# Attention pass: granularity of the second image's row loads and of the semaphores that track saved value slots

A Trainium2 kernel in raw Bass, reviewed for correctness before it was run.

## The reference

~~~python
import numpy as np
import jax
import jax.numpy as jnp
def _softmax(x, axis=-1):
    return jax.nn.softmax(x, axis=axis)
def _gelu(x):
    return jax.nn.gelu(x, approximate=True)
def _silu(x):
    return jax.nn.silu(x)
def _sigmoid(x):
    return jax.nn.sigmoid(x)
def _layernorm(x, axis=-1, eps=1e-05):
    m = jnp.mean(x, axis=axis, keepdims=True)
    v = jnp.var(x, axis=axis, keepdims=True)
    return (x - m) / jnp.sqrt(v + eps)
def _scatter_add(tgt, idx, src, axis=0):
    return tgt.at[idx].add(src)
def _segment_sum(src, seg, n):
    return jax.ops.segment_sum(src, seg, n)
kernel_name = 'mk_conv_preact_d2_conv_nhwc192_r2_d35baf'
def setup_inputs(seed: int=0):
    np.random.seed(seed)
    _w = jnp.asarray
    def _rec_inputs():
        import jax
        import jax.numpy as jnp
        _gk = jax.random.key(seed)
        x = -0.0002221 + 1 * jax.random.normal(jax.random.fold_in(_gk, 1), (2, 128, 128, 96), jnp.float32)
        return x
    x = _rec_inputs()
    def _L0_conv_setup():
        import jax, jax.numpy as jnp
        import numpy as np
        DN = ('NHWC', 'HWIO', 'NHWC')
        def _mdta(x, w_qkv, b_qkv, w_dw, b_dw, temperature, w_out, b_out):
            B, H, W, C = x.shape
            heads = temperature.shape[1]
            c = C // heads
            qkv = jax.lax.conv_general_dilated(x, w_qkv, (1, 1), 'SAME', dimension_numbers=DN) + b_qkv
            qkv = jax.lax.conv_general_dilated(qkv, w_dw, (1, 1), 'SAME', dimension_numbers=DN, feature_group_count=3 * C) + b_dw
            q, k, v = jnp.split(qkv, 3, axis=-1)
            def to_heads(t):
                return t.reshape(B, H * W, heads, c).transpose(0, 2, 3, 1)
            q, k, v = (to_heads(q), to_heads(k), to_heads(v))
            q = q / jnp.maximum(jnp.linalg.norm(q, axis=-1, keepdims=True), 1e-12)
            k = k / jnp.maximum(jnp.linalg.norm(k, axis=-1, keepdims=True), 1e-12)
            attn = jnp.einsum('bhcn,bhdn->bhcd', q, k) * temperature
            attn = jax.nn.softmax(attn, axis=-1)
            out = jnp.einsum('bhcd,bhdn->bhcn', attn, v)
            out = out.transpose(0, 3, 1, 2).reshape(B, H, W, C)
            out = jax.lax.conv_general_dilated(out, w_out, (1, 1), 'SAME', dimension_numbers=DN) + b_out
            return out
        key = jax.random.key(seed)
        ks = jax.random.split(key, 5)
        B, H, W, C = (2, 128, 128, 96)
        heads = 4
        x = jax.random.normal(ks[0], (B, H, W, C), dtype=jnp.float32)
        w_qkv = jax.random.normal(ks[1], (1, 1, C, 3 * C), dtype=jnp.float32) * 0.05
        b_qkv = jnp.zeros((3 * C,), dtype=jnp.float32)
        w_dw = jax.random.normal(ks[2], (3, 3, 1, 3 * C), dtype=jnp.float32) * 0.05
        b_dw = jnp.zeros((3 * C,), dtype=jnp.float32)
        temperature = jnp.ones((1, heads, 1, 1), dtype=jnp.float32)
        w_out = jax.random.normal(ks[3], (1, 1, C, C), dtype=jnp.float32) * 0.05
        b_out = jnp.zeros((C,), dtype=jnp.float32)
        return {'x': x, 'w_qkv': w_qkv, 'b_qkv': b_qkv, 'w_dw': w_dw, 'b_dw': b_dw, 'temperature': temperature, 'w_out': w_out, 'b_out': b_out}
    _L0_conv_all = _L0_conv_setup()
    _L0_conv_in = {k: v for k, v in _L0_conv_all.items() if k in ('w_qkv', 'b_qkv', 'w_dw', 'b_dw', 'temperature', 'w_out', 'b_out')}
    del _L0_conv_all
    def _L1_conv_setup():
        import jax, jax.numpy as jnp
        import numpy as np
        G = 16
        K = 3
        key = jax.random.key(seed)
        feature = jax.random.normal(key, (2, 64, 96, 96), dtype=jnp.float32)
        return {'feature': feature}
    _L1_conv_all = _L1_conv_setup()
    _L1_conv_in = {k: v for k, v in _L1_conv_all.items() if k in ()}
    del _L1_conv_all
    return {'x': x, 'L0_conv_w_qkv': _L0_conv_in['w_qkv'], 'L0_conv_b_qkv': _L0_conv_in['b_qkv'], 'L0_conv_w_dw': _L0_conv_in['w_dw'], 'L0_conv_b_dw': _L0_conv_in['b_dw'], 'L0_conv_temperature': _L0_conv_in['temperature'], 'L0_conv_w_out': _L0_conv_in['w_out'], 'L0_conv_b_out': _L0_conv_in['b_out']}
def reference(x, L0_conv_w_qkv, L0_conv_b_qkv, L0_conv_w_dw, L0_conv_b_dw, L0_conv_temperature, L0_conv_w_out, L0_conv_b_out):
    import jax
    import jax.numpy as jnp
    def _L0_conv_ref(x, w_qkv, b_qkv, w_dw, b_dw, temperature, w_out, b_out):
        import jax, jax.numpy as jnp
        import numpy as np
        DN = ('NHWC', 'HWIO', 'NHWC')
        def _mdta(x, w_qkv, b_qkv, w_dw, b_dw, temperature, w_out, b_out):
            B, H, W, C = x.shape
            heads = temperature.shape[1]
            c = C // heads
            qkv = jax.lax.conv_general_dilated(x, w_qkv, (1, 1), 'SAME', dimension_numbers=DN) + b_qkv
            qkv = jax.lax.conv_general_dilated(qkv, w_dw, (1, 1), 'SAME', dimension_numbers=DN, feature_group_count=3 * C) + b_dw
            q, k, v = jnp.split(qkv, 3, axis=-1)
            def to_heads(t):
                return t.reshape(B, H * W, heads, c).transpose(0, 2, 3, 1)
            q, k, v = (to_heads(q), to_heads(k), to_heads(v))
            q = q / jnp.maximum(jnp.linalg.norm(q, axis=-1, keepdims=True), 1e-12)
            k = k / jnp.maximum(jnp.linalg.norm(k, axis=-1, keepdims=True), 1e-12)
            attn = jnp.einsum('bhcn,bhdn->bhcd', q, k) * temperature
            attn = jax.nn.softmax(attn, axis=-1)
            out = jnp.einsum('bhcd,bhdn->bhcn', attn, v)
            out = out.transpose(0, 3, 1, 2).reshape(B, H, W, C)
            out = jax.lax.conv_general_dilated(out, w_out, (1, 1), 'SAME', dimension_numbers=DN) + b_out
            return out
        return _mdta(x, w_qkv, b_qkv, w_dw, b_dw, temperature, w_out, b_out)
    def _L1_conv_ref(feature):
        import jax, jax.numpy as jnp
        import numpy as np
        G = 16
        K = 3
        B, C, H, W = feature.shape
        Cg = C // G
        Hm, Wm = (H - K + 1, W - K + 1)
        L = Hm * Wm
        slices = [feature[:, :, ki:ki + Hm, kj:kj + Wm] for ki in range(K) for kj in range(K)]
        patches = jnp.stack(slices, axis=2)
        motif = patches.reshape(B, G, Cg * 9, L).reshape(B, G, 9, Cg, L)
        gram = jnp.einsum('bgjcl,bgjdl->bgjcd', motif, motif)
        sq = jnp.einsum('bgjcl,bgjcl->bgjc', motif, motif)
        d2 = sq[..., :, None] + sq[..., None, :] - 2.0 * gram
        eye = jnp.eye(Cg, dtype=bool)
        d2 = jnp.where(eye, jnp.inf, d2)
        nn_idx = jnp.argmin(d2, axis=-1)
        u_max = jnp.max(nn_idx, axis=-1)
        c_max = jnp.sum(nn_idx == u_max[..., None], axis=-1).astype(feature.dtype)
        motif_nn = jnp.take_along_axis(motif, u_max[..., None, None], axis=3)
        term = jnp.floor(motif * motif_nn * c_max[..., None, None] / Cg)
        batch_mask = (jnp.arange(B) != 0).astype(feature.dtype).reshape(B, 1, 1, 1, 1)
        out_ser = motif * batch_mask + term
        ser2 = out_ser.reshape(B, G, 9 * Cg, L).reshape(B, G, Cg, 9, Hm, Wm)
        out = jnp.zeros((B, G, Cg, H, W), feature.dtype)
        for k in range(K * K):
            ki, kj = (k // K, k % K)
            out = out.at[:, :, :, ki:ki + Hm, kj:kj + Wm].add(ser2[:, :, :, k])
        return out.reshape(B, C, H, W)
    def _gn(v, G=32, eps=1e-05):
        B_, H_, W_, C_ = v.shape
        g = v.reshape(B_, H_, W_, G, C_ // G)
        m = jnp.mean(g, axis=(1, 2, 4), keepdims=True)
        s = jnp.var(g, axis=(1, 2, 4), keepdims=True)
        return ((g - m) / jnp.sqrt(s + eps)).reshape(v.shape)
    def _ln_c(v, eps=1e-06):
        m = jnp.mean(v, axis=-1, keepdims=True)
        s = jnp.var(v, axis=-1, keepdims=True)
        return (v - m) / jnp.sqrt(s + eps)
    def _ln_t(v, eps=1e-05):
        m = jnp.mean(v, axis=-1, keepdims=True)
        s = jnp.var(v, axis=-1, keepdims=True)
        return (v - m) / jnp.sqrt(s + eps)
    def _to_tokens(v):
        B_, H_, W_, C_ = v.shape
        return v.reshape(B_, H_ * W_, C_)
    def _from_tokens(t, like):
        return t.reshape(like.shape)
    x = x + _L0_conv_ref(_gn(x), L0_conv_w_qkv, L0_conv_b_qkv, L0_conv_w_dw, L0_conv_b_dw, L0_conv_temperature, L0_conv_w_out, L0_conv_b_out)
    x = x + _L1_conv_ref(_gn(x))
    return x
_drawn_inputs = setup_inputs
def setup_inputs(seed=0):
    import zlib
    import numpy as np
    out = dict(_drawn_inputs(seed))
    spreads = {'L0_conv_b_qkv': (0.0, 0.289),
     'L0_conv_b_dw': (0.0, 0.1),
     'L0_conv_temperature': (1.0, 0.6),
     'L0_conv_b_out': (0.0, 0.1)}
    factors = {}
    for name, (base, spread) in spreads.items():
        noise = np.random.default_rng([zlib.crc32(name.encode()), seed]).standard_normal(out[name].shape)
        drawn = base * np.exp(spread * noise) if base else spread * noise
        out[name] = jnp.asarray(drawn.astype(out[name].dtype))
    for name, factor in factors.items():
        out[name] = (out[name] * factor).astype(out[name].dtype)
    return out
~~~

## The kernel before

This version passed the check below.

Parts that the change does not touch are left out, as marked.

~~~python
from contextlib import ExitStack
import concourse.bass as bass
from concourse import mybir
ALU = mybir.AluOpType
ACT = mybir.ActivationFunctionType
X = mybir.AxisListType.X
F32 = mybir.dt.float32
F16 = mybir.dt.float16
BF16 = mybir.dt.bfloat16
I32 = mybir.dt.int32
U32 = mybir.dt.uint32
P = 128
B, H, W, C = 2, 128, 128, 96
HEADS = 4
HC = C // HEADS
CV = C + 1
GN = 32
GC = C // GN
TAPS = [(dy, dx) for dy in range(3) for dx in range(3)]
WSCALE = 1024.0
PLANE = W * C
MG = 16
MC = 8
KK = 9
MR = MC * KK
HM, WM = W - 2, C - 2
ROUND = 1.5 * 2.0 ** 23
BIG = 1.0e30
TWO_ONES = 0x3C003C00
PADW = W + 2
XCR = C + 6
QROWS = 32
NQ = H // QROWS
CK = 3 * MC
CW = 5 * CK
HH = C // 2
SLOTS = 12
SLOT = 8 * PADW
WV = C + 64
V_TERMS = ((0, 2, ALU.subtract), (1, 2, ALU.add), (2, 1, ALU.subtract), (3, 1, ALU.subtract))
SLAB = 16
SLABS = H // SLAB
AHEAD_ROWS = 33
# ... lines 44 to 89 left out
def group_stats_root(nc, act, k, ps, mom, summed, rooted):
    act.wait_ge(summed, 2)
    nc.scalar.activation(mom[:, 1, :], ps[:, 1, :], ACT.Sqrt, bias=k["eps"][:, 0:1]).then_inc(rooted, 1)
def channel_moments(nc, dve, c, k, part, mom, mom_c, ps, ps_col, sems):
    group_stats(nc, dve, c, k["stats"], k["dev"], part, ps, mom, sems["stat_ready"], sems["stat_summed"],
                sems["stat_rooted"])
    c.then_wait(nc.vector.tensor_copy(mom_c[0:1].rearrange("p m (g j) -> p m g j", j=GC),
                                      mom[0:1].unsqueeze(3).to_broadcast([1, 2, GN, GC])))
    dve.sem_inc(sems["mom_row"], 1)
    dve.wait_ge(sems["mom_col"], 1)
    nc.vector.tensor_scalar(k["mom_t"][:, 0:1], ps_col[0:C, 0:1], -1.0, None, ALU.mult)
    c.then_wait(nc.vector.tensor_copy(k["mom_t"][:, 1:2], ps_col[0:C, 1:2]))
    dve.sem_inc(sems["mom_col"], 1)
def channel_moments_sums(nc, pe, k, part, mom_c, ps, ps_col, sems):
    group_stats_sums(nc, pe, k, part, ps, sems["stat_ready"], sems["stat_summed"])
    pe.wait_ge(sems["mom_row"], 1)
    for j in range(2):
        last = nc.tensor.matmul(ps_col[0:C, j:j + 1], mom_c[0:1, j, :], k["ident"][0:1, 0:1], start=True, stop=True)
    last.then_inc(sems["mom_col"], 1)
STACKS, STACKS_C = 4, 9
def stack_weights(eng, hi, lo, wa, wb, sem):
# ... lines 111 to 119 left out
def prepare(nc, k, ins, x, img, att_sems):
    BLOCK = 4 * C
    with ExitStack() as ctx:
        sb = lambda n, s, d: ctx.enter_context(nc.sbuf_tensor(n, s, d))
        psum = lambda n: ctx.enter_context(nc.psum_tensor(n, [P, 512], F32))
        sem = lambda n: ctx.enter_context(nc.semaphore(n))
# ... lines 126 to 153 left out
        IDENT, COMBINED, DIAG = 2, 6, 7
# ... lines 155 to 276 left out
                nc.scalar.activation(taps[:, :, 3 * i:3 * i + 3], dw_t[:, 0:2, u:KK:3], ACT.Copy, scale=WSCALE)
                nc.scalar.activation(k["taps_v"][:, 3 * i:3 * i + 3], dw_t[:, 2, u:KK:3], ACT.Copy, scale=WSCALE)
            nc.scalar.activation(w_t[:].rearrange("p h c -> p (h c)"), ps_t[0:C, 0:2 * CV], ACT.Copy).then_inc(made, 1)
            act.wait_ge(made, 2)
            act.wait_ge(zeroed, COMBINED)
            for t in range(12):
                last = nc.scalar.activation(diag_w[:, 0, t, :], k["ident"][0:C, 0:C], ACT.Identity,
                                            scale=taps[:, 0, t:t + 1])
                if t % 4 == 3:
                    last.then_inc(diag_a, 1)
            for j in range(6):
                h, g = divmod(j, 3)
                at = (slice(None), slice(4 * g, 4 * g + 4), slice(C * h, C * h + C))
                act.wait_ge(folded, j + 1)
                product = ps_w[j][0:CV, 0:BLOCK].rearrange("p (t o) -> p t o", o=C)
                nc.scalar.activation(wqk_hi[at], product, ACT.Copy)
                nc.scalar.activation(w_32[at], product, ACT.Copy).then_inc(rounded, 1)
            act.wait_ge(split, 6)
            stack_rest(act, wqk_hi, wqk_lo, k["wc"], stacked_c)
            group_stats_root(nc, act, k, sums, mom, att_sems["stat_summed"], att_sems["stat_rooted"])
        @block.tensor
        def _(pe):
            pe.wait_ge(zeroed, IDENT)
            pe.wait_ge(made, 1)
            rows = lambda n: k["ident"][0:n, 0:n]
            for h in range(3):
                of = w_aug[:, 2 * C:3 * C] if h == 2 else w_qk[:, C * h:C * h + C]
                nc.tensor.transpose(ps_t[0:C, CV * h:CV * h + CV], of, rows(CV))
            for h in range(3):
                of = dw[:, 2 * C:3 * C] if h == 2 else dw_qk[:, C * h:C * h + C]
                last = nc.tensor.transpose(dw_t[:, h, :], of, rows(KK + 1))
            last.then_inc(turned, 1)
            pe.wait_ge(made, 2)
            for j in range(6):
                h, g = divmod(j, 3)
                if h == 0:
                    pe.wait_ge(diag_a, g + 1)
                else:
                    pe.wait_ge(zeroed, DIAG)
                last = nc.tensor.matmul(ps_w[j][0:CV, 0:BLOCK], w_t[:, h, :],
                                        diag_w[:, h, 4 * g:4 * g + 4, :].rearrange("p t o -> p (t o)"), start=True,
                                        stop=(g != 1), skip_group_check=True)
                if g == 1:
                    for i in range(2):
                        last = nc.tensor.matmul(ps_w[j][0:CV, 3 * C * i:3 * C * i + C], last_c[:, :],
                                                b_mid[:, i, C * h:C * h + C], start=False, stop=True,
                                                skip_group_check=True)
                last.then_inc(folded, 1)
            channel_moments_sums(nc, pe, k, part, mom_c, sums, ps_col, att_sems)
ATT_SEMS = ("stat_ready", "stat_summed", "stat_rooted", "a_dve", "padded", "ones_in", "turned", "normed", "v0_made",
            "v_made", "hi_done", "lo_done", "mom_row", "mom_col", "conv_done", "s_made", "t_made", "d_made", "y_made",
            "qk_hi", "qk_lo", "gram_done", "gram_out", "att", "att_pe", "att_act", "wf_split", "pivot_in", "pivot_out",
            "outs", "o_s", "o_t", "o_a", "evac") \
    + ("rows_ready0", "rows_ready1", "parts_in0", "parts_in1", "parts_in2", "saved0", "saved1", "saved2",
       "dup_in0", "dup_in1", "dup_in2")
def attention(nc, b, k, x, img, shared, v_dram, x1_rows, x1_out, sems):
    UNITS = H // 4
    PAIRS = H // 2
    MOVES = 5
    AHEAD = 3
    RELOADS = 3
    AGAIN = list(range(16, UNITS - SLOTS)) + list(range(16))
    ORDER = list(range(24, UNITS)) + list(range(UNITS - SLOTS, 24)) + AGAIN
    CHUNKS = (3, 2, 0, 1)
    STRETCHES = ((0, 8), (8, 14), (14, 22), (22, UNITS))
    slot_out = [ORDER[n % SLOTS] % SLOTS for n in range(UNITS)]
    C2 = 2 * C
    with ExitStack() as ctx:
        sb = lambda n, s, d: ctx.enter_context(nc.sbuf_tensor(f"{n}{b}", s, d))
        psum = lambda n, s: ctx.enter_context(nc.psum_tensor(f"{n}{b}", s, F32))
        xa = shared[:, 0:SLOTS * SLOT].rearrange("p (s i x) -> p s i x", s=SLOTS, i=8)
        xb = sb("xb", [P, SLOTS, 8, PADW], F16)
        xc = sb("xc", [XCR, SLOTS, 8, PADW], F16)
        z = sb("z", [C, 18, W], F32)
        vt = sb("vt", [C, 2, 8, W], F32)
        low = sb("low", [C, 3, 8, PADW], F16)
        part = sb("part", [P, GN], F32)
        mom_t = k["mom_t"]
        side = sb("side", [P, 2, 2, C2], F32)
        td = sb("td", [P, 2, 2, C2], F32)
        y = sb("y_s", [P, 2, 2, C2], F32)
        qk = sb("qk", [P, 4, 2, 2 * C2], F16)
        gram = sb("gram", [C, 2, C2], F32)
        g_sum = sb("g_sum", [C, 2, C], F32)
        diag = sb("diag", [C, 2, C], F32)
        inv = sb("inv", [C, 3, 2], F32)
        sc = sb("sc", [HH, 2, HH], F32)
        small = sb("small", [HH, 5, 2], F32)
        probs = sb("probs", [HH, 2, C], F32)
        mix = sb("mix", [C, C], F32)
        dev_w = (y[:].rearrange("p s r o -> p (s r o)")[:, 0:20 * GN]
                 .rearrange("p (a g e) -> p a g e", a=2, g=GN))
        wfa, wfb = sb("wfa", [P, 12, C], F16), sb("wfb", [P, 12, C], F16)
        wfc = sb("wfc", [XCR, 4, C], F16)
        ps = [psum(f"ps_a{j}_", [P, 2, 512]) for j in range(2)]
        ps_g = psum("ps_g", [P, 512])
        ps_f = psum("ps_s", [P, 512])
        ps_s = ps_f[:, 0:2 * GN].rearrange("p (a g) -> p a g", g=GN)
        ps_w = psum("ps_w", [P, 2, 512])
        (stat_ready, stat_summed, stat_rooted, dve_own, padded, ones_in, turned, normed, v0_made, v_made, hi_done,
         lo_done, mom_row, mom_col, conv_done, s_made, t_made, d_made, y_made, qk_hi, qk_lo, gram_done, gram_out, att,
         att_pe, att_act, wf_split, pivot_in, pivot_out, outs, o_s, o_t, o_a, evac) = (sems[n] for n in ATT_SEMS[:34])
        rows_ready = [sems[f"rows_ready{j}"] for j in range(2)]
        parts_in = [sems[f"parts_in{j}"] for j in range(3)]
        dup_in = [sems[f"dup_in{j}"] for j in range(3)]
        saved = [sems[f"saved{j}"] for j in range(3)]
        spreads = [len(range(j, UNITS, 3)) for j in range(3)]
        in_slot = lambda t, s: t[:, s].rearrange("p i x -> p (i x)")
        flat = lambda t, u: in_slot(t, u % SLOTS)
        dram = lambda t, u: t[:, SLOT * u:SLOT * u + SLOT]
        def reloads_seen(m):
            r = (UNITS + m) % 3
            return 16 * MOVES * spreads[r] + 16 * RELOADS * (len(range(r, UNITS + m, 3)) - spreads[r])
        LINES = (1, 2, 0, 3)
        wide = (ps[1][:, 0, :], ps[1][:, 1, :], ps_w[:, 0, :], ps_w[:, 1, :])
        rest = (ps[0][:, 0, :], ps[0][:, 1, :], ps_g[:, :], ps_f[:, :])
        taps_of = lambda bank: bank[:, 0:3 * C].rearrange("p (t o) -> p t o", o=C)
        tail_of = lambda bank: bank[:, 3 * C:4 * C]
        PARTS = ((3, 32, 0, 32), (2, 32, 2, 32), (0, 32, 4, 32), (1, 16, 6, 16), (1, 16, 8, 16))
        rows_of = lambda u: slice(0 if u == 0 else 4 * u + 1, min(4 * u + 5, H))
        block = ctx.enter_context(nc.Block())
        @block.sync
        def _(sp):
            def load_stretch(j):
                if b == 0:
                    return
                if j >= 2:
                    sp.wait_ge(turned, STRETCHES[j - 2][1] + 1)
                rows = slice(rows_of(STRETCHES[j][0]).start, rows_of(STRETCHES[j][1] - 1).stop)
                sp.dma_start(img[:, rows, :], x[b][:, rows, :]).then_inc(rows_ready[j % 2], 16)
            def spread(u):
                sp.wait_ge(lo_done, u + 1)
                lo = lambda c, d: low[32 * c:32 * c + 32, u % 3].rearrange("p i x -> p (i x)")[:, d:SLOT]
                done = parts_in[u % 3]
                sp.dma_start(flat(xa, u)[C:P], lo(0, 0)).then_inc(done, 16)
                sp.dma_start(flat(xb, u)[C:P], lo(1, 0)).then_inc(done, 16)
                for dx in range(3):
                    sp.dma_start(flat(xc, u)[32 * dx:32 * dx + 32, 0:SLOT - dx], lo(2, dx)).then_inc(done, 16)
            def save(u):
                sp.wait_ge(parts_in[u % 3], 16 * MOVES * (u // 3 + 1))
                sp.wait_ge(dup_in[u % 3], 16 * (u // 3 + 1))
                for t, d, n in ((xa, v_dram[0], P), (xb, v_dram[1], P), (xc, v_dram[2], C)):
                    sp.dma_start(dram(d, u), flat(t, u)[0:n]).then_inc(saved[u // 8], 16)
            def reload(m):
                u, slot, done = AGAIN[m], slot_out[m], parts_in[(UNITS + m) % 3]
                sp.wait_ge(outs, 2 * m + 2)
                sp.wait_ge(done, reloads_seen(m))
                for t, d, n in ((xa, v_dram[0], P), (xb, v_dram[1], P), (xc, v_dram[2], C)):
                    sp.dma_start(in_slot(t, slot)[0:n], dram(d, u)).then_inc(done, 16)
            sp.dma_start(xc[C:XCR].rearrange("p s i x -> p s (i x)"),
                         k["ones_v"][:, :].unsqueeze(1).to_broadcast([6, SLOTS, SLOT])).then_inc(ones_in, 16)
            sp.wait_ge(padded, 2)
            for u in range(AHEAD):
                spread(u)
            load_stretch(1)
            for u in range(UNITS):
                if u == 2:
                    load_stretch(2)
                if u == 8:
                    load_stretch(3)
                if u + AHEAD < UNITS:
                    spread(u + AHEAD)
                if u < UNITS - SLOTS:
                    save(u)
            def store(j):
                q = CHUNKS[j]
                sp.wait_ge(evac, (j + 1) * (QROWS // 4))
                rows = slice(QROWS * q, QROWS * q + QROWS)
                sp.dma_start(x1_rows[:, QROWS * C * q:QROWS * C * (q + 1)],
                             img[:, rows, :].rearrange("p a c -> p (a c)")).then_inc(x1_out, 16)
            for m in range(len(AGAIN)):
                reload(m)
                if m % 8 == 7 and b == 0:
                    store(m // 8)
            if b == 0:
                for j in range(len(AGAIN) // 8, NQ):
                    store(j)
        @block.gpsimd
        def _(pool):
            nc.gpsimd.memset(z[:, 0, :], 0.0).then_inc(padded, 1)
            nc.gpsimd.memset(xc[0:C, :, 7, W:PADW], 0.0)
            for col in (0, W + 1):
                nc.gpsimd.memset(xa[0:C, :, :, col:col + 1], 0.0)
                last = nc.gpsimd.memset(low[:, :, :, col:col + 1], 0.0)
            last.then_inc(padded, 1)
            def v_terms(u, which):
                at, out = 4 * (u % 4), vt[:, u % 2].rearrange("p (j i) x -> p i j x", i=4)
                row = lambda d: z[:, at + d:at + d + 3:2, :]
                if 0 in which:
                    if u == UNITS - 1:
                        nc.gpsimd.memset(z[:, at + 5, :], 0.0).then_inc(padded, 1)
                        pool.wait_ge(padded, 3)
                    pool.wait_ge(normed, u + 2)
                    if u >= 2:
                        pool.wait_ge(lo_done, u - 1)
                for i, (p_, q_, op) in enumerate(V_TERMS):
                    if i in which:
                        last = nc.gpsimd.tensor_tensor(out[:, i], row(p_), row(q_), op)
                if 3 in which:
                    last.then_inc(v_made, 1)
            def even_sum(n):
                pool.wait_ge(s_made, n + 1)
                if n >= 2:
                    pool.wait_ge(y_made, n - 1)
                nc.gpsimd.tensor_tensor(td[:, n % 2, 0], side[:, n % 2, 0], side[:, n % 2, 1], ALU.add
                                        ).then_inc(t_made, 1)
            pool.wait_ge(padded, 2)
            for u in range(1, AHEAD + 1):
                v_terms(u, range(4))
            nc.gpsimd.memset(probs[:], 0.0)
            for n in range(PAIRS):
                even_sum(n)
                if n // 2 + 1 + AHEAD < UNITS:
# ... lines 490 to 498 left out
        def _(dve):
# ... lines 500 to 642 left out
            def part_stats(j, groups):
                q, rows = PARTS[j][:2]
                row = QROWS * q + (QROWS - rows if j == len(PARTS) - 1 else 0)
                for g in groups:
                    last = nc.vector.bn_stats(k["stats"][:, g, j, :], img[:, row:row + rows, GC * g:GC * g + GC])
# ... lines 648 to 658 left out
                c.then_wait(nc.vector.scalar_tensor_tensor(dev_w[:, 1, :, of], dev_w[:, 1, :, of],
                                                           float(rows * GC // 2), each(2), ALU.mult, ALU.add))
            def first_sums():
                c.then_wait(nc.vector.tensor_reduce(k["sums"][:, 0], dev_w[:, :, :, 0:6], X, ALU.add))
            def pivot_sum():
                c.then_wait(nc.vector.tensor_tensor(part[:, :], stat(0)[:, :, 0, 1], stat(0)[:, :, 1, 1], ALU.add))
                dve.sem_inc(pivot_in, 1)
            def pivot_copy():
                dve.wait_ge(pivot_out, 1)
                c.then_wait(nc.vector.tensor_scalar(k["pivot"][:, :], ps_s[:, 0, :], 0.5, None, ALU.mult))
            def share(n, first, steps, j):
                i = n - first
                if 0 <= i < steps:
                    groups = range(GN * i // steps, GN * (i + 1) // steps)
                    if i == 0:
                        dve.wait_ge(evac, min(first, 8 * (j + 1)))
                    last = part_stats(j, groups)
                    if i == steps - 1:
                        c.then_wait(last)
            for n in range(UNITS):
                outer_rows(n)
                if n > 0:
                    inner_rows(n - 1)
                share(n, 8, 8, 0)
                share(n, 16, 6, 1)
                share(n, 24, 5, 2)
                share(n, 28, 4, 3)
                if n == 16:
                    pivot_sum()
                if n == 18:
                    pivot_copy()
                if n == 20:
                    part_sums(0)
                if n == 22:
                    part_sums(1)
                if n == 29:
                    part_sums(2)
                if n == 30:
                    first_sums()
            inner_rows(UNITS - 1)
            dve.wait_ge(evac, UNITS)
            c.then_wait(part_stats(4, range(GN)))
            part_sums(3, 2)
            c.then_wait(nc.vector.tensor_reduce(k["sums"][:, 1], dev_w[:, :, :, 6:10], X, ALU.add))
        @block.scalar
        def _(act):
            def high(u):
                if u == 0:
                    act.wait_ge(v0_made, 1)
                else:
                    act.wait_ge(v_made, u)
                if u >= SLOTS:
                    act.wait_ge(conv_done, 4 * (u - SLOTS) + 4)
                    act.wait_ge(saved[(u - SLOTS) // 8], 16 * 3 * min(8, UNITS - SLOTS - (u - SLOTS) // 8 * 8))
                nc.scalar.activation(xa[0:C, u % SLOTS, :, 1:W + 1], vt[:, u % 2], ACT.Identity, scale=mom_t[:, 1:2]
                                     ).then_inc(hi_done, 1)
            def duplicate(u):
                act.wait_ge(hi_done, u + 1)
                act.dma_start(flat(xb, u)[0:C], flat(xa, u)[0:C]).then_inc(dup_in[u % 3], 16)
            def centred(rows, src):
                return nc.scalar.activation(z[:, rows, :].rearrange("p r x -> p (r x)"), src, ACT.Identity,
                                            bias=mom_t[:, 0:1])
            def norm(u):
                act.wait_ge(turned, u + 2)
                if u >= 4:
                    act.wait_ge(v_made, u - 3)
                s, at = u % 2, 4 * (u % 4) + 2
                n = 3 if u == UNITS - 1 else 4
                if u % 4 == 3 and n == 4:
                    centred(slice(0, 2), ps_w[0:C, s, 2 * W:4 * W])
                centred(slice(at, at + n), ps_w[0:C, s, 0:n * W]).then_inc(normed, 1)
            def inner(n):
                act.wait_ge(conv_done, 2 * n + 1)
                if n >= 2:
                    act.wait_ge(t_made, n - 1)
                    act.wait_ge(d_made, n - 1)
                nc.scalar.activation(side[:, n % 2], ps[n % 2][:, 1, 0:2 * C2].rearrange("p (r o) -> p r o", r=2),
                                     ACT.Copy).then_inc(s_made, 1)
            def qk_high(n):
                act.wait_ge(y_made, n + 1)
                if n >= 4:
                    act.wait_ge(gram_done, n - 3)
                nc.scalar.activation(qk[:, n % 4, :, 0:C2], y[:, n % 2], ACT.Copy).then_inc(qk_hi, 1)
            def lay_out(t):
                i, d = divmod(t, 3)
                by = k["taps_v"][:, t:t + 1]
                for to, of in ((k["wv_u"][:, t, 0:C], slice(0, C)), (k["wv_u"][:, t, C:WV], slice(0, WV - C)),
                               (k["wv_c"][:, i, 32 * d:32 * d + 32], slice(64, C))):
                    nc.scalar.activation(to, k["w_v"][:, of], ACT.Identity, scale=by)
            act.wait_ge(turned, 1)
            centred(slice(1, 2), ps_w[0:C, 1, 0:W]).then_inc(normed, 1)
            for u in range(3):
                norm(u)
            act.wait_ge(padded, 2)
            for u in range(AHEAD):
                high(u)
                duplicate(u)
                if u + 3 < AHEAD + 2:
                    norm(u + 3)
            for u in range(UNITS):
                inner(2 * u)
                if u + AHEAD < UNITS:
                    high(u + AHEAD)
                qk_high(2 * u)
                if u + AHEAD < UNITS:
                    duplicate(u + AHEAD)
                inner(2 * u + 1)
                if u + AHEAD + 2 < UNITS:
                    norm(u + AHEAD + 2)
                qk_high(2 * u + 1)
                if b == 0 and 4 <= u < 16:
                    lay_out(u - 4)
            act.wait_ge(gram_done, PAIRS + 1)
# ... lines 772 to 795 left out
        def _(pe):
            def rows_in(u):
                if b > 0:
                    j = sum(u >= end for _, end in STRETCHES)
                    pe.wait_ge(rows_ready[j % 2], 16 * (j // 2 + 1))
            def turn(u):
# ... lines 802 to 810 left out
            def conv(out, u, slot, j, lines, wa, wb, wc, ready=None):
                for i in lines:
                    mm = lambda a, w, first, end: nc.tensor.matmul(out(i), a, w, start=first, stop=end)
                    edge = (u == 0 and j == 0 and i == 0) or (u == UNITS - 1 and j == 1 and i == 3)
                    if ready is not None:
                        ready(i)
# ... lines 817 to 823 left out
            PLACE = ((0, 0), (1, 0), (1, 1), (0, 1))
            INNER, OUTER = (1, 2), (0, 3)
# ... lines 826 to 854 left out
            LAG = 2
            for u in range(UNITS):
                pe.wait_ge(parts_in[u % 3], 16 * MOVES * (u // 3 + 1))
                pe.wait_ge(dup_in[u % 3], 16 * (u // 3 + 1))
                for n in (2 * u, 2 * u + 1):
                    conv_qk(n)
                    if n % 2 == 0 and u + 3 + AHEAD < UNITS:
                        turn(u + 3 + AHEAD)
                    if n >= LAG:
# ... lines 864 to 922 left out
GRAM_SEMS = ("m_ready", "m_summed", "m_rooted", "m_dve", "m_set_up", "m_normed", "m_hi", "m_lo", "turned_h", "turned_l",
             "out_h", "out_l", "chunk_done", "f_out", "grams_out", "post_pe", "post_act", "picks", "picks_spread",
             "pick_pe", "grams_out2", "next_in", "next_stats", "lo_first", "sum_done", "sum_out0", "sum_out1")
def motif_grams(nc, b, k, img, shared, fc_ahead, x_after, f_dram, x1_rows, x1_out, att_sems, sems):
    CHUNK = 24
    COLS = CHUNK + 2
    PIECE = 12
    PIECES = C // PIECE
    HALF = PIECE // 2
    UNITS = C // 2
    PER_PIECE = PIECE // 2
    PER_CHUNK = CHUNK // 2
    SHARES = 9
    BLOCKS = 31
    XP = W + 2
    TCOLS = MG * COLS * CK
    LAG = 2
    with ExitStack() as ctx:
        sb = lambda n, s, d: ctx.enter_context(nc.sbuf_tensor(f"{n}{b}", s, d))
# ... lines 942 to 968 left out
        bank = [ctx.enter_context(nc.psum_tensor(f"ps_m{j}_{b}", [P, 512], F32)) for j in range(8)]
        acc, ps_hi, ps_lo = bank[0:4], bank[4:6], bank[6:8]
        ps_s, ps_t, ps_a = bank[7], bank[4:7], bank[0:2]
        (ready, summed, rooted, own, set_up, normed, hi_done, lo_done, turn_hi, turn_lo, out_hi, out_lo, chunk_done,
         f_out, gram_out, post_pe, post_act, picks, picks_spread, pick_pe, gram_out2, next_in,
         next_stats, lo_first, sum_done, *sum_out) = (sems[n] for n in GRAM_SEMS)
        SUM_ROWS, SUM_PART = 8, 16
        NORM_EVERY = 6 if b == 0 else 3
        SUM_FIRST = UNITS - 2 * (H // SUM_ROWS) + 1
        PER = 6
# ... lines 979 to 985 left out
        def places(u):
            q = min(u // PER_CHUNK, C // CHUNK - 1)
            at = [(q, 2 * u - CHUNK * q)]
            return ([(q - 1, CHUNK)] if u == PER_CHUNK * q and q > 0 else []) + at
        block = ctx.enter_context(nc.Block())
        @block.sync
# ... lines 992 to 1032 left out
        def _(act):
# ... lines 1034 to 1054 left out
            for u in range(UNITS):
                out(u)
                if u % PER_PIECE == PER_PIECE - 1 and u // PER_PIECE + 2 < PIECES:
                    high(u // PER_PIECE + 2)
            for j in (0, 2):
# ... lines 1060 to 1063 left out
            for j in range(3):
                n = min(PER, MG - PER * j)
                act.wait_ge(post_pe, j + 1)
                nc.scalar.activation(g_turn[:, PER * j:PER * j + n, :],
# ... lines 1068 to 1070 left out
        def _(pe):
# ... lines 1072 to 1082 left out
            def turn(u):
                if u == 0:
                    pe.wait_ge(set_up, 4 if b == 0 else 13)
                if u < PER_PIECE and u % (PER_PIECE // 2) == 0:
                    pe.wait_ge(hi_done, u // (PER_PIECE // 2) + 1)
                    pe.wait_ge(lo_first, u // (PER_PIECE // 2) + 1)
                if u >= PER_PIECE and u % PER_PIECE == 0:
                    pe.wait_ge(hi_done, u // PER_PIECE + 2)
                    pe.wait_ge(lo_done, u // PER_PIECE)
# ... lines 1092 to 1100 left out
            def first_need(m):
                q = min(m // 8, 3)
                return min(3 * m + 5, CHUNK * q + COLS - 1, C - 1) // 2
            def gram(m, groups=range(MG)):
                q = min(m // 8, 3)
                s, at = q % 2, 3 * m - CHUNK * q
                last = None
# ... lines 1108 to 1132 left out
            for u in range(UNITS):
                turn(u)
                while m < BLOCKS and first_need(m) <= u - LAG:
                    gram(m)
                    m += 1
# ... lines 1138 to 1171 left out
        def _(dve):
# ... lines 1173 to 1211 left out
            def next_share(u):
                q, at = divmod(u, PER_CHUNK)
                if x_after is not None and at < SHARES:
                    if u % PER_CHUNK == 0:
                        dve.wait_ge(next_in, 16 * (q + 1))
# ... lines 1217 to 1227 left out
            def sum_rows(t):
                q, at = t * SUM_ROWS // SUM_PART, t * SUM_ROWS % SUM_PART
                if t == 0:
                    dve.wait_ge(normed, PIECES + 1)
                if q >= 2 and at == 0:
                    dve.wait_ge(sum_out[q % 2], 16 * (q // 2))
                rows = [(0, SUM_ROWS, 2)]
# ... lines 1235 to 1255 left out
            for u in range(UNITS):
                if u % NORM_EVERY == 0 and u // NORM_EVERY + 2 < PIECES:
                    norm(u // NORM_EVERY + 2)
                out(u)
                next_share(u)
                if b > 0 and u >= SUM_FIRST and (u - SUM_FIRST) % 2 == 0:
                    sum_rows((u - SUM_FIRST) // 2)
            for j in (1, 3):
# ... lines 1264 to 1266 left out
            for j in range(3):
                n = min(PER, MG - PER * j)
                third = slice(PER * j, PER * j + n)
                dve.wait_ge(post_pe, 3 + j + 1)
# ... lines 1271 to 1281 left out
            c.then_wait(nc.vector.scalar_tensor_tensor(
                d2[:], blk[:], -2.0, ps_a[0][0:MR, 0:MG * MC].rearrange("p (g d) -> p g d", d=MC), ALU.mult, ALU.add))
            c.then_wait(nc.vector.tensor_reduce(mn[:, :], d2[:], X, ALU.min))
            c.then_wait(nc.vector.tensor_tensor(d2[:], d2[:], mn[:, :].unsqueeze(2).to_broadcast([MR, MG, MC]),
                                                ALU.is_equal))
            c.then_wait(nc.vector.tensor_tensor(tmp[:], iota8, d2[:], ALU.mult))
            c.then_wait(nc.vector.tensor_reduce(mn[:, :], tmp[:], X, ALU.min))
            dve.sem_inc(pick_pe, 1)
            dve.wait_ge(post_pe, 8)
# ... lines 1291 to 1316 left out
def motif_terms(nc, b, k, x, room, shared, fc_ahead, f_dram, out, gram_sems, att_sems):
    R = SLAB
    N = SLABS
    SLOTS = 4
    OUTS = 2
    NR = R + 2
    BR = 4
    HALF = NR // 2
    PRODS, RNDS = 4, 3
    with ExitStack() as ctx:
        sb = lambda n, s, d: ctx.enter_context(nc.sbuf_tensor(f"{n}{b}", s, d))
        sem = lambda n: ctx.enter_context(nc.semaphore(f"{n}{b}"))
# ... lines 1329 to 1347 left out
        acc = [ctx.enter_context(nc.psum_tensor(f"acc{s}_{b}", [P, R // BR, 512], F32)) for s in range(2)]
# ... lines 1349 to 1359 left out
        LAST = (N - 2, N - 1)
        after = {i: number[(i, KK - 1)] + 1 for i in range(N)}
        landings = lambda i: 16 * sum(1 if j < 2 else 2 for j in range(i % SLOTS, i + 1, SLOTS))
        last_row = lambda i: min(R * i + R - 1, HM - 1)
        def product_made(eng, n):
            eng.wait_ge(prod_p if on_pool[n] else prod_v, sum(p == on_pool[n] for p in on_pool[:n + 1]))
# ... lines 1366 to 1394 left out
        def _(sp):
# ... lines 1396 to 1400 left out
            for n, (i, sh) in enumerate(steps):
                if sh >= 1:
# ... lines 1403 to 1405 left out
                    sp.dma_start(near[MC - sh:P:MC, i % SLOTS, run(i)], near2[MC - sh:P:MC, i % SLOTS, run(i)]
                                 ).then_inc(moved[i % 2], 16)
                if sh == 5 and i + 2 < N:
                    if i >= 2:
                        product_made(sp, number[(i - 2, KK - 1)])
                        product_made(sp, number[(i - 2, KK - 2)])
                    load_rows(fc, f_dram, i + 2, fc_in)
                if sh == 4 and i == N - 2 and room is not None:
                    product_made(sp, number[(N - 3, KK - 1)])
                    rows = slice(0, AHEAD_ROWS)
                    sp.dma_start(room[:, rows, :], x[b + 1][:, rows, :]).then_inc(att_sems["rows_ready0"], 16)
                if sh == 7 and i in LAST:
                    sp.wait_ge(stored[i % OUTS], 16 * (i // OUTS))
                    sp.dma_start(done_rows[:, i % OUTS, :], out_p[:, R * i * C:(R * i + R) * C]).then_inc(last_rows, 16)
            for i in LAST:
                for h in range(2):
                    sp.wait_ge(out_ready, LAST[0] + 2 * (i - LAST[0]) + h + 1)
                    rows = slice((R * i + R // 2 * h) * C, (R * i + R // 2 * h + R // 2) * C)
                    sp.dma_start(out_p[:, rows], done_rows[:, i % OUTS, R // 2 * C * h:R // 2 * C * (h + 1)]
                                 ).then_inc(last_rows, 16)
            sp.wait_ge(last_rows, 16 * 3 * len(LAST))
            for j in range(OUTS):
                sp.wait_ge(stored[j], 16 * (N // OUTS - sum(i % OUTS == j for i in LAST)))
        @block.gpsimd
        def _(pool):
# ... lines 1431 to 1446 left out
            for n, (i, sh) in enumerate(steps):
                if sh in (1, 3, 5, 7) and i + 2 < N:
                    product_made(pool, n)
                    if sh == 1 and i + 2 == N - 1:
                        nc.gpsimd.memset(near[:, (i + 2) % SLOTS, R * C:NR * C], 0.0).then_inc(edged, 1)
                    h = sh // 2 % 2
                    gather(i + 2, sh // 4, part_run(i + 2, h), h)
                if i >= 2 and sh == 2:
                    add_out(i - 2)
                if on_pool[n]:
# ... lines 1457 to 1459 left out
        def _(dve):
# ... lines 1461 to 1483 left out
            LAG = 2
            for n in range(len(steps) + LAG):
                if n < len(steps) and not on_pool[n]:
                    product_inputs(dve, n)
                    product(nc.vector, n).then_inc(prod_v, 1)
                if n >= LAG:
                    overshoot(n - LAG)
            dve.wait_ge(last_rows, 16 * len(LAST))
            for i in LAST:
                dve.wait_ge(acc_done, after[i])
# ... lines 1494 to 1499 left out
        def _(act):
# ... lines 1501 to 1509 left out
            for n, (i, sh) in enumerate(steps):
# ... lines 1511 to 1518 left out
                nc.scalar.activation(rnd[:, n % RNDS], rnd_m[:, n % 2], ACT.Identity,
                                     bias=k["minus_round"][:, 0:1]).then_inc(rnd_done, 1)
                if i >= 2 and sh == 0:
                    finish(i - 2)
        @block.tensor
        def _(pe):
            for n, (i, sh) in enumerate(steps):
                dx = TAPS[sh][1]
                bank = acc[i % 2]
                if sh == 0:
                    if i == 0 and b + 1 < B:
                        channel_moments_sums(nc, pe, k, part, mom_c, next_sums, next_col, att_sems)
                    if i == 1 and b + 1 < B:
                        pe.wait_ge(att_sems["mom_col"], 2)
                    if i >= 2:
# ... lines 1534 to 1547 left out
def build(nc, x, w_qkv, b_qkv, w_dw, b_dw, temperature, w_out, b_out, out):
    f_dram = [nc.dram_tensor(f"f_planes{b}", (H, PLANE), F32).ap() for b in range(B)]
    v_dram = [[nc.dram_tensor(f"v_{n}{b}", (r, (H // 4 - SLOTS) * SLOT), F16).ap() for n, r in (("a", P), ("b", P), ("c", C))]
# ... lines 1551 to 1553 left out
    with ExitStack() as ctx:
        sb = lambda n, s, d: ctx.enter_context(nc.sbuf_tensor(n, s, d))
# ... lines 1556 to 1576 left out
        x1_out = ctx.enter_context(nc.semaphore("x1_out"))
        gram_sems = {n: ctx.enter_context(nc.semaphore(n)) for n in GRAM_SEMS}
        att_sems = {n: ctx.enter_context(nc.semaphore(n)) for n in ATT_SEMS}
        fc_ahead = ctx.enter_context(nc.semaphore("fc_ahead"))
        shared = sb("shared", [P, SLOTS * SLOT], F16)
        held = ExitStack()
        img = held.enter_context(nc.sbuf_tensor("img0", [P, H, C], F32))
        prepare(nc, k, ins, x, img, att_sems)
        for b in range(B):
# ... lines 1586 to 1589 left out
            img = held.enter_context(nc.sbuf_tensor(f"img{b + 1}", [P, H, C], F32)) if b + 1 < B else None
            motif_terms(nc, b, k, x, img, shared, fc_ahead, f_dram[b], out, gram_sems, att_sems)
_INS = ["x", "L0_conv_w_qkv", "L0_conv_b_qkv", "L0_conv_w_dw", "L0_conv_b_dw", "L0_conv_temperature",
        "L0_conv_w_out", "L0_conv_b_out"]
def kernel(**inputs):
# ... lines 1595 to 1600 left out
    for name in _INS:
        a = np.ascontiguousarray(inputs[name])
        arrays[f"in_{name}"] = a
        args.append(nc.dram_tensor(f"in_{name}", a.shape, my.dt.from_np(a.dtype), kind="ExternalInput").ap())
    out = nc.dram_tensor("out_0", (B, H, W, C), F32, kind="ExternalOutput").ap()
# ... lines 1606 to 1609 left out
~~~

## The change

The second image's rows are brought into SBUF in many short stretches of two units each, issued every second trip of the sync engine's loop, in place of three long loads. This spreads the load traffic between the spreads and saves on the same queue. The saves of value slots to DRAM are also tracked in groups of four units instead of eight. A slot can then be written again as soon as a smaller batch of saves has landed.

~~~diff
--- before.py
+++ after.py
@@ -326,9 +326,9 @@
 ATT_SEMS = ("stat_ready", "stat_summed", "stat_rooted", "a_dve", "padded", "ones_in", "turned", "normed", "v0_made",
             "v_made", "hi_done", "lo_done", "mom_row", "mom_col", "conv_done", "s_made", "t_made", "d_made", "y_made",
             "qk_hi", "qk_lo", "gram_done", "gram_out", "att", "att_pe", "att_act", "wf_split", "pivot_in", "pivot_out",
             "outs", "o_s", "o_t", "o_a", "evac") \
-    + ("rows_ready0", "rows_ready1", "parts_in0", "parts_in1", "parts_in2", "saved0", "saved1", "saved2",
+    + ("rows_ready0", "rows_ready1", "parts_in0", "parts_in1", "parts_in2", "saved0", "saved1", "saved2", "saved3", "saved4",
        "dup_in0", "dup_in1", "dup_in2")
 def attention(nc, b, k, x, img, shared, v_dram, x1_rows, x1_out, sems):
     UNITS = H // 4
     PAIRS = H // 2
@@ -337,9 +337,9 @@
     RELOADS = 3
     AGAIN = list(range(16, UNITS - SLOTS)) + list(range(16))
     ORDER = list(range(24, UNITS)) + list(range(UNITS - SLOTS, 24)) + AGAIN
     CHUNKS = (3, 2, 0, 1)
-    STRETCHES = ((0, 8), (8, 14), (14, 22), (22, UNITS))
+    STRETCHES = ((0, 8),) + tuple((u, u + 2) for u in range(8, UNITS, 2))
     slot_out = [ORDER[n % SLOTS] % SLOTS for n in range(UNITS)]
     C2 = 2 * C
     with ExitStack() as ctx:
         sb = lambda n, s, d: ctx.enter_context(nc.sbuf_tensor(f"{n}{b}", s, d))
@@ -378,9 +378,10 @@
          att_pe, att_act, wf_split, pivot_in, pivot_out, outs, o_s, o_t, o_a, evac) = (sems[n] for n in ATT_SEMS[:34])
         rows_ready = [sems[f"rows_ready{j}"] for j in range(2)]
         parts_in = [sems[f"parts_in{j}"] for j in range(3)]
         dup_in = [sems[f"dup_in{j}"] for j in range(3)]
-        saved = [sems[f"saved{j}"] for j in range(3)]
+        SAVES = 4
+        saved = [sems[f"saved{j}"] for j in range((UNITS - SLOTS) // SAVES)]
         spreads = [len(range(j, UNITS, 3)) for j in range(3)]
         in_slot = lambda t, s: t[:, s].rearrange("p i x -> p (i x)")
         flat = lambda t, u: in_slot(t, u % SLOTS)
         dram = lambda t, u: t[:, SLOT * u:SLOT * u + SLOT]
@@ -415,9 +416,9 @@
             def save(u):
                 sp.wait_ge(parts_in[u % 3], 16 * MOVES * (u // 3 + 1))
                 sp.wait_ge(dup_in[u % 3], 16 * (u // 3 + 1))
                 for t, d, n in ((xa, v_dram[0], P), (xb, v_dram[1], P), (xc, v_dram[2], C)):
-                    sp.dma_start(dram(d, u), flat(t, u)[0:n]).then_inc(saved[u // 8], 16)
+                    sp.dma_start(dram(d, u), flat(t, u)[0:n]).then_inc(saved[u // SAVES], 16)
             def reload(m):
                 u, slot, done = AGAIN[m], slot_out[m], parts_in[(UNITS + m) % 3]
                 sp.wait_ge(outs, 2 * m + 2)
                 sp.wait_ge(done, reloads_seen(m))
@@ -427,14 +428,11 @@
                          k["ones_v"][:, :].unsqueeze(1).to_broadcast([6, SLOTS, SLOT])).then_inc(ones_in, 16)
             sp.wait_ge(padded, 2)
             for u in range(AHEAD):
                 spread(u)
-            load_stretch(1)
             for u in range(UNITS):
-                if u == 2:
-                    load_stretch(2)
-                if u == 8:
-                    load_stretch(3)
+                if u % 2 == 0 and u // 2 + 1 < len(STRETCHES):
+                    load_stretch(u // 2 + 1)
                 if u + AHEAD < UNITS:
                     spread(u + AHEAD)
                 if u < UNITS - SLOTS:
                     save(u)
@@ -708,9 +706,9 @@
                 else:
                     act.wait_ge(v_made, u)
                 if u >= SLOTS:
                     act.wait_ge(conv_done, 4 * (u - SLOTS) + 4)
-                    act.wait_ge(saved[(u - SLOTS) // 8], 16 * 3 * min(8, UNITS - SLOTS - (u - SLOTS) // 8 * 8))
+                    act.wait_ge(saved[(u - SLOTS) // SAVES], 16 * 3 * SAVES)
                 nc.scalar.activation(xa[0:C, u % SLOTS, :, 1:W + 1], vt[:, u % 2], ACT.Identity, scale=mom_t[:, 1:2]
                                      ).then_inc(hi_done, 1)
             def duplicate(u):
                 act.wait_ge(hi_done, u + 1)
~~~

## The check

The check is the build for the chip, then a run in the instruction-level simulator with its race detector on. The run must end, and the outputs must be finite and agree with the reference within bounds. The ways it can end:

A. it passes
B. a data race: two accesses to the same memory (SBUF, PSUM or DRAM) that nothing orders, a PSUM bank conflict among them
C. a semaphore race: a wait that different increments can meet, or an increment or clear that is not ordered with a wait and can change what the wait sees
D. deadlock or hang: instructions wait on each other for ever, whether the build finds the cycle, the simulator stops, or the run times out
E. NaN or inf turns up in an output or on the way
F. wrong values: finite, but they differ from the reference by more than the check allows
G. a read of memory that was never written or still holds another tile's data, or an access out of bounds
H. the build refuses the kernel: no space, an operand or instruction that the hardware rules do not allow, or a check of the builder such as low-precision accumulation
I. the chip stops the program with an error

## The review, before the run

Constants: `UNITS` = 32, `SLOTS` = 12, `AHEAD` = 3 and `UNITS - SLOTS` = 20. `STRETCHES` becomes (0,8), (8,10), …, (30,32), which is 13 entries.

**Row coverage.** `rows_of` gives stretch 0 rows 0–32, matching `AHEAD_ROWS = 33`. Stretch 1 is rows 33–40, and the last stretch stops at `min(129, 128)`. There are no gaps or overlaps. The condition `u // 2 + 1 < len(STRETCHES)` issues j = 1..12 at u = 0, 2, …, 22, each once.

**`rows_ready` counts.** The PE waits for `16 * (j // 2 + 1)` on `rows_ready[j % 2]`. Stretch 0 comes from `motif_terms` and brings `rows_ready0` to 16. Stretches 2, 4, …, 12 take it to 112, and the odd ones take `rows_ready1` to 96. Each wait needs every earlier load on its semaphore.

Loads j-2 and j share a semaphore. Load j waits `turned >= STRETCHES[j - 2][1] + 1`. `norm(u)` waits `turned >= u + 2`, so this value means the last unit of stretch j-2 has been transposed. The PE has therefore already passed the wait for load j-2, so two loads in flight never share a semaphore.

**Deadlock on the sync queue (least trusted).** There are now eleven blocking waits where there were two. For j ≥ 2, issued at u = 2(j-1), the wait is `turned >= 2j + 5` = u + 7, so `turn(u + 5)` must be done. The old waits at u = 2 (9) and u = 8 (15) had this same distance.

- The PE loop calls `turn(u' + 6)` after `conv_qk(2u')`, so `turn(u + 5)` falls at u' = u - 1. It needs the parts of unit u - 1, and the sync engine has already issued spreads through u + 2.
- With two `ps_w` halves, `turn(u + 5)` needs `norm(u + 3)`, which ACT runs in trip u - 2 after `high(u + 1)`.
- That `high` needs saves no later than unit u - 8, and saves through u - 1 have been issued.
- `low` has three buffers, so a unit needs the spread three units before it, which is also issued.
- `turn(u + 5)` itself reads stretch j-2, which was issued four trips earlier.
- The last case, u = 22, waits for 29, meaning `turn(27)` in PE trip 21. Its spread was issued in sync trip 18.

No wait depends on work behind it in the sync queue. In the other direction, PE trip 24 needs stretch 12 for `turn(30)`, and sync trip 22 issues it.

**`saved` counts.** Twenty saved units in groups of four make five groups, and `saved0`–`saved4` exist. Each gets 4 units × 3 DMAs × 16 = 192, and ACT waits `16 * 3 * SAVES` = 192. The division is exact, so dropping `min` is safe. Waiting for the full total leaves no ambiguity about which DMA landed, as the Trainium skill's "DMA: Bandwidth & Descriptors" requires.

**Slot reuse.** `high(u)` overwrites the slot of unit u - 12 and waits for the group containing that unit. `duplicate(u)` follows on `hi_done`. `spread(u)` waits `lo_done >= u + 1`, and the low part follows the high part. No writer relied on the wider group. Saves needed are at most u - 9, so the wait is weaker than before and adds no cycle.

**Reload from DRAM.** `reload` has no direct wait on `saved`. By `high(31)`, ACT has waited on all five groups in full. The PE consumes those last units before any `outs`, and `reload(m)` waits on `outs`. The order holds transitively.

**Semaphore bookkeeping.** The unpacking uses `ATT_SEMS[:34]`. The first tuple has exactly 34 names and the new names come after it. Other lookups shown are by name. Two more semaphores are small against the 256 on the core, of which some are reserved. The clear between images is not shown. Every new semaphore is created from `ATT_SEMS`, and each ends with its final value already waited on.

**Image 0.** `load_stretch` returns at once for `b == 0`, so only the save grouping changes there.

**Numerics, shapes and dtypes.** No arithmetic changed. The DMAs are narrower row slices of the same tensors.

**Residual risk.** An omitted line could index `saved` by eights, the clear could list names by hand, or the semaphore pool could be nearly full.

A 91%, B 2%, C 2%, D 2%, E 0.3%, F 0.7%, G 0.5%, H 1.3%, I 0.2%

Forecast: A.

## The result

The version passed the check. It also gave the right result on a Trainium2 chip.

## An earlier try

An earlier version of this change deadlocked:

~~~text
DeadlockException: Deadlock detected!
simulate(): machine quiescent with 6 timeline(s) still parked — deadlock:
  core 0 I-12547: parked on SemWait { wait: SyncWait { sync_type: semaphore, id: 134, ant_name: Some("turned"), wait_mode: sem_ge_imm, wait_value: Some(11), wait_reg: None }, receive_overhead_ns: 0 }
  core 0 I-13002: parked on SemWait { wait: SyncWait { sync_type: semaphore, id: 143, ant_name: Some("s_made"), wait_mode: sem_ge_imm, wait_value: Some(7), wait_reg: None }, receive_overhead_ns: 8 }
  core 0 I-13532: parked on SemWait { wait: SyncWait { sync_type: semaphore, id: 143, ant_name: Some("s_made"), wait_mode: sem_ge_imm, wait_value: Some(7), wait_reg: None }, receive_overhead_ns: 7 }
  core 0 I-13536: parked on DeviceAcquire { device: Engine { engine: DVE, component: WAIT_STAGE }, role: OTHER, parts: DeviceParts { mask: 65535, mode: 0 } }
  core 0 I-14756: parked on SemWait { wait: SyncWait { sync_type: semaphore, id: 142, ant_name: Some("conv_done"), wait_mode: sem_ge_imm, wait_value: Some(13), wait_reg: None }, receive_overhead_ns: 4 }
[cut]
~~~

From that version to this one:

~~~diff
--- before.py
+++ after.py
@@ -423,23 +423,21 @@
                 sp.wait_ge(outs, 2 * m + 2)
                 sp.wait_ge(done, reloads_seen(m))
                 for t, d, n in ((xa, v_dram[0], P), (xb, v_dram[1], P), (xc, v_dram[2], C)):
                     sp.dma_start(in_slot(t, slot)[0:n], dram(d, u)).then_inc(done, 16)
             sp.dma_start(xc[C:XCR].rearrange("p s i x -> p s (i x)"),
                          k["ones_v"][:, :].unsqueeze(1).to_broadcast([6, SLOTS, SLOT])).then_inc(ones_in, 16)
             sp.wait_ge(padded, 2)
             for u in range(AHEAD):
                 spread(u)
-            load_stretch(1)
-            load_stretch(2)
             for u in range(UNITS):
-                if u % 2 == 0 and u // 2 + 3 < len(STRETCHES):
-                    load_stretch(u // 2 + 3)
+                if u % 2 == 0 and u // 2 + 1 < len(STRETCHES):
+                    load_stretch(u // 2 + 1)
                 if u + AHEAD < UNITS:
                     spread(u + AHEAD)
                 if u < UNITS - SLOTS:
                     save(u)
             def store(j):
                 q = CHUNKS[j]
                 sp.wait_ge(evac, (j + 1) * (QROWS // 4))
                 rows = slice(QROWS * q, QROWS * q + QROWS)
                 sp.dma_start(x1_rows[:, QROWS * C * q:QROWS * C * (q + 1)],
~~~

## Which parts matter

Each of these was run through the same check:

- the change without its part at lines 419 to 419 (from `sp.dma_start(dram(d, u), flat(t, u)[0:n]).then_inc(saved[u // 8], 16)`) of the kernel before: failed with a semaphore race ("SemaphoreRace: SP (I-612) increments semaphore 168:saved1 from 192 to 208 and is not ordered after Activation (I-2958)'s wait for it >= 192, which can be met by SP (I-590) (incremented it to 112), SP (I-591) (incremented it to 128), SP (I-592) (incremented it to 144), SP (I-601) (incremented it to 160), SP (I-602) (incremented it to 176), SP (I-603) (incremented it to 192) and also by SP (I-591) (incremented it to 128), SP (I-592) (incremented it to 144), SP (I-601) (incremented it to 160), SP (I-602) (incremented it to 176), SP (I-603) (incremented it t")
- the change without its part at lines 712 to 712 (from `act.wait_ge(saved[(u - SLOTS) // 8], 16 * 3 * min(8, UNITS - SLOTS - (`) of the kernel before: deadlocked ("DeadlockException: Deadlock detected! / simulate(): machine quiescent with 41 timeline(s) still parked — deadlock: /   core 0 I-1640: parked on SemWait { wait: SyncWait { sync_type: semaphore, id: 147, ant_name: Some("qk_hi"), wait_mode: sem_ge_imm, wait_value: Some(19), wait_reg: None }, receive_overhead_ns: 11 }")

## Why

**Load schedule (riskiest).** The sync engine runs its queue in order, and `load_stretch(j)` with j ≥ 2 blocks on `sp.wait_ge(turned, STRETCHES[j - 2][1] + 1)`. That value is 2j + 5.

The bound comes from the PE. At the top of sync trip u, spreads through unit u + 2 have been issued. PE trip u' needs the parts of unit u' and calls `turn(u + 3 + AHEAD)`, that is `turn(u' + 6)`, after its first `conv_qk`. So, counting only the spreads, `turn(u + 8)` is the last one reachable. By `act.wait_ge(turned, u + 2)` in `norm`, that brings `turned` to u + 10.

This version issues j = u // 2 + 1, so it waits for u + 7. That is three below this limit from the spreads, the same distance as the old waits at u = 2 (9) and u = 8 (15).

**The earlier try decides this.** It differed only in where the loads were issued: stretches 1 and 2 before the loop, then `load_stretch(u // 2 + 3)`. In trip u it waits for 2(u // 2 + 3) + 5 = u + 11, one past u + 10.

- In code order the wait of `load_stretch(3)` stands first in trip u = 0. `spread(3)` stands behind it in the same trip.
- The wait needs `turned >= 11`, so `turn(9)`, so PE trip 3, so the parts of unit 3, so `spread(3)`. The sync engine is the waiter and also holds the instruction that would release it.
- The tool prints `turned` parked at 11, `conv_done` at 13 and `s_made` at 7. `inner(n)` waits for 2n + 1 = 13 at n = 6, the first pair of unit 3. `even_sum(n)` waits for n + 1 = 7 at the same n.
- ACT also waits for 11, in `norm(9)`, but that comes in its trip 4, after the `inner(6)` of trip 3, where the wait for 13 places it. By elimination among the lines shown, the waiter on 11 is the sync engine.

**`saved` groups.** Twenty units are saved in fours. Each of the five semaphores gets 4 × 3 × 16 = 192, and ACT waits for `16 * 3 * SAVES` = 192, the whole total. Both sides index by `SAVES`. Two runs show that the lines belong together.

- With the increment left at `saved[u // 8]`, `saved1` collects units 8 to 15 and runs to 384, while ACT waits for 192. The increment from 192 to 208 is the thirteenth DMA on it, the first of unit 12, and nothing orders it after the wait. The tool reports that semaphore race. The wait would also watch the wrong units: `saved1` now has to stand for units 4 to 7.
- With the wait left in eights, ACT wants 384 on `saved0`, which stops at 192. The first such wait is `high(12)` in ACT trip 9, after `inner(18)` and before `qk_high(18)`. `qk_hi` therefore stops at 18, and the tool shows a wait for 19 that never ends.

**Row semaphores.** Loads j - 2 and j share `rows_ready[j % 2]`. The wait on `turned` puts load j after the PE has used the last unit of stretch j - 2, so `16 * (j // 2 + 1)` cannot be met early.

**Not settled.** A lead of one stretch more, `u // 2 + 2`, would wait for u + 9, inside the counted bound; not run. The short stretches without the new `saved` groups, and the reverse: not run. The part cut from the earlier try's trace may show where the PE was parked. Whether the change is faster is not shown.

## On a chip

The result states that this version also gave the right result on a Trainium2 chip, so what stays open is other timings of the DMAs. The Trainium skill's "DMA: Bandwidth & Descriptors" says that up to 16 engines finish a DMA independently and only the full count means the data has landed; the code meets that by waiting for whole totals on `saved` and by never having two row loads in flight on one `rows_ready` semaphore.

## The review in hindsight

The forecast was right, and it named the sync queue as the least trusted place, which is where the earlier try failed. The deciding step was to turn the wait into "`turned >= 2j + 5` = u + 7, so `turn(u + 5)` must be done" and to set it against "the sync engine has already issued spreads through u + 2". Repeated with `u // 2 + 3`, the same arithmetic gives `turn(u + 9)` in PE trip u + 3, whose spread is not yet issued: the deadlock that was seen.

The `saved` count, 192 against 192 over five exact groups, was also right, and both runs with a line left out confirm that the increment and the wait need the same grouping.

One statement is loose: "stretch j-2, which was issued four trips earlier" does not hold for j = 2, where stretch 0 is loaded by `motif_terms`. The conclusion is unaffected. The review showed the schedule safe but did not give its margin of three against the spreads, which would have given a reader an upper limit on how far the loads can be moved forward.

## What to carry to other kernels

When a blocking prefetch moves earlier in an in-order queue, write its wait value and the highest value reachable from work already issued on that queue as functions of the trip; here, against the u + 10 that the spreads allow, u + 7 passes and u + 11 deadlocks. When the grouping of a completion semaphore changes, change the index on the incrementing side and both the index and the value on the waiting side, and leave no wait that different increments can meet; here each wait on `saved` equals the whole total of its group. A wait below the total gave a semaphore race and a wait above it a deadlock.
